# A change to a kernel

A Trainium2 kernel in raw Bass. Each change is traced through the code before it is run; then its result is given, and at the end why.

## The inputs

From the reference program:

~~~python
kernel_name = 'mk_dlrm_tower_d1_rec_r8_8f3510'
~~~

The reference program's inputs, by name, type and shape:

~~~text
dense_ctx: float32 [1024, 16]
ids: int32 [1024, 32]
tbl_0: float32 [1000, 32]
tbl_1: float32 [125000, 32]
tbl_2: float32 [125000, 32]
tbl_3: float32 [12500, 32]
tbl_4: float32 [12500, 32]
tbl_5: float32 [1000, 32]
tbl_6: float32 [1000, 32]
tbl_7: float32 [1250, 32]
tbl_8: float32 [12500, 32]
tbl_9: float32 [12500, 32]
tbl_10: float32 [12500, 32]
tbl_11: float32 [1000, 32]
tbl_12: float32 [12500, 32]
tbl_13: float32 [1000, 32]
tbl_14: float32 [1000, 32]
tbl_15: float32 [12500, 32]
tbl_16: float32 [125000, 32]
tbl_17: float32 [1250, 32]
tbl_18: float32 [125000, 32]
tbl_19: float32 [1250, 32]
tbl_20: float32 [1250, 32]
tbl_21: float32 [12500, 32]
tbl_22: float32 [1000, 32]
tbl_23: float32 [12500, 32]
tbl_24: float32 [1000, 32]
tbl_25: float32 [1250, 32]
tbl_26: float32 [125000, 32]
tbl_27: float32 [1000, 32]
tbl_28: float32 [125000, 32]
tbl_29: float32 [1250, 32]
tbl_30: float32 [1250, 32]
tbl_31: float32 [1250, 32]
W_top1: float32 [272, 512]
b_top1: float32 [512]
W_top2: float32 [512, 256]
b_top2: float32 [256]
W_top3: float32 [256, 1]
L0_rec_filter_0: float32 [1, 1024, 128]
L0_rec_filter_1: float32 [1, 4096, 128]
~~~

## The kernel

This version passes the check below. Lines that stand in the diff are not repeated here, as marked.

~~~python
from contextlib import ExitStack
import numpy as np
import concourse.bass as bass
from concourse import mybir
ALU = mybir.AluOpType
ACT = mybir.ActivationFunctionType
AX = mybir.AxisListType
F32 = mybir.dt.float32
F32R = mybir.dt.float32r
I32 = mybir.dt.int32
P = 128
B, F, D, N = 1024, 32, 32, 128
GROUPS = B // P
CPG = 8
DPC = D // CPG
COLS = DPC * P
CHUNKS = GROUPS * CPG
# ... lines 18 to 32 stand in the diff
    if s < HEAD:
        return s + PER - HEAD
    k, j = divmod(s - HEAD, PER)
    return j + 2 if k == LAST else j
def decode(s):
    j = place(s)
# ... lines 39 to 89 stand in the diff
        zsum = sb("zsum", [P, 2, B])
        wt1_sb = sb("wt1_sb", [P, 2, H1])
        wt1d_sb = sb("wt1d_sb", [DENSE, H1])
        wt2_sb = sb("wt2_sb", [P, H1 // P, H2])
        wt3_sb = sb("wt3_sb", [P, H2 // P])
        bt1_sb = sb("bt1_sb", [P, H1 // P])
# ... lines 96 to 110 stand in the diff
        y_sb = ring[0:1, 6 * 512:8 * 512]
        ids_in, f1_in, f0_in, const_in, tower_in = (
# ... lines 113 to 141 stand in the diff
            sp.dma_start(wt3_sb[:], wt3).then_inc(tower_in, 16)
# ... lines 143 to 148 stand in the diff
        @block.gpsimd
        def _(pool):
            def load_ids(g):
                nc.gpsimd.tensor_copy(ids_now[:], ids_sb[:, g, :] if isinstance(g, int)
                                      else ids_sb[:, bass.ds(g, 1), :].rearrange("p a f -> p (a f)")
                                      ).then_inc(ids_ready, 1)
                pool.wait_ge(ids_ready, g + 1)
            def gather(f):
# ... lines 157 to 188 stand in the diff
                        gather(f)
            pool.wait_ge(ids_in, 16)
# ... lines 191 to 225 stand in the diff
            def store_e4(c):
                act.wait_ge(e4_spread, c + 1)
                nc.scalar.activation(e4[:], misc[:], ACT.Copy).then_inc(e4_ready, 1)
            def round_16(c):
                act.wait_ge(p16_ready, c + 1)
                if not (isinstance(c, int) and c == 0):
                    act.wait_ge(acc0_done, c)
# ... lines 233 to 280 stand in the diff
            relu_c0(0, 0)
            for s in range(2, HEAD):
                round_step(s, static)
                if s == 3:
                    store_est(1, 1)
                if s == 5:
                    store_e4(1)
            with act.Fori(0, (CHUNKS - 2) // 2) as i:
                iteration(0, i)
# ... lines 290 to 302 stand in the diff
                    if half:
                        act.wait_ge(y_sum, 1)
                    nc.scalar.activation(h2[:, m], acc1[:, m], ACT.Relu,
                                         bias=bt2_sb[:, m:m + 1]).then_inc(h2_ready, 1)
                act.wait_ge(y_sum, half + 1)
                nc.scalar.activation(y_sb[:, 512 * half:512 * (half + 1)], acc0[0:1, :],
                                     ACT.Copy).then_inc(y_ready, 1)
        @block.vector
        def _(dve):
            def product(s, n):
                layer, c, item = decode(s)
# ... lines 314 to 339 stand in the diff
                    dve.wait_ge(x16_ready, c)
                nc.vector.tensor_tensor(p16[:], misc[:], e4[:], ALU.mult).then_inc(p16_ready, 1)
            def lo_16(c):
                dve.wait_ge(x16_hi, c + 1)
                nc.vector.tensor_tensor(x16[F:2 * F], p16[F:2 * F], x16[F:2 * F].bitcast(F32),
                                        ALU.subtract).then_inc(x16_ready, 1)
            def zslice(layer, g):
# ... lines 347 to 356 stand in the diff
                z = zslice(1, g)
                nc.vector.scalar_tensor_tensor(out=z, in0=acc1[:, parity], scalar=0.0, in1=z,
                                               op0=ALU.max, op1=ALU.add).then_inc(z1_added, 1)
            def iteration(k, base=None):
# ... lines 361 to 382 stand in the diff
            dve.wait_ge(split_hi, 1)
            nc.vector.tensor_tensor(f16[2 * F:3 * F], w0a_raw[2 * F:3 * F, 4, :],
                                    f16[2 * F:3 * F].bitcast(F32), ALU.subtract).then_inc(split_lo, 1)
            nc.vector.memset(f16[3 * F:4 * F].bitcast(F32), 0.0).then_inc(split_lo, 1)
            dve.wait_ge(split_hi, 2)
            nc.vector.tensor_tensor(f0l[:], w0a_raw[:, 0:4, :], f0h[:].bitcast(F32),
                                    ALU.subtract).then_inc(split_lo, 1)
            dve.wait_ge(split_hi, 3)
            nc.vector.tensor_tensor(f1l[:], w1_raw, f1h[:].bitcast(F32),
                                    ALU.subtract).then_inc(split_lo, 1)
            dve.wait_ge(consts_ready, 2)
# ... lines 394 to 410 stand in the diff
                iteration(1, i)
# ... lines 412 to 419 stand in the diff
            for half in range(2):
                for layer in range(2):
                    gs = slice(half * GROUPS // 2, (half + 1) * GROUPS // 2)
                    nc.vector.tensor_reduce(
                        zsum[:, layer, 512 * half:512 * (half + 1)].rearrange("p (g b) -> p g b", b=P),
                        zacc[:, layer, gs, :].rearrange("p g (d b) -> p g b d", b=P),
                        AX.X, ALU.add).then_inc(z_ready, 1)
        @block.tensor
# ... lines 428 to 464 stand in the diff
                pe.matmul(acc0[:], f16[:], x16[:], start=False, stop=True).then_inc(acc0_done, 1)
            def turn(c):
                pe.wait_ge(staged, c + 1)
# ... lines 468 to 474 stand in the diff
                pe.wait_ge(est_ready, c + 1)
                pe.matmul(misc[:], shift[:, 5], est[:, parity], start=True,
                          stop=True).then_inc(e4_spread, 1)
# ... lines 478 to 484 stand in the diff
                    products(s, n)
# ... lines 486 to 503 stand in the diff
            products(1, static)
            products_16(0)
            for s in range(2, 2 + AHEAD):
                spread_step(s, static)
            for s in range(2, HEAD):
                if s == 3:
                    turn(1)
                if s == 5:
                    spread_e4(1, 1)
                spread_step(s + AHEAD, static)
                products(s, static)
            with pe.Fori(0, (CHUNKS - 2) // 2) as i:
                iteration(0, i)
# ... lines 517 to 523 stand in the diff
                for m in range(H1 // P):
# ... lines 525 to 531 stand in the diff
                              stop=True).then_inc(h1_sum, 1)
                for m in range(H2 // P):
                    if half:
                        pe.wait_ge(h2_ready, m + 1)
                    for t in range(H1 // P):
                        if m == 0:
                            pe.wait_ge(h1_ready, 4 * half + t + 1)
                        mm = pe.matmul(acc1[:, m], wt2_sb[:, t, m * P:(m + 1) * P], h1[:, t],
                                       start=(t == 0), stop=(t == H1 // P - 1))
                    mm.then_inc(h2_sum, 1)
                if half:
                    pe.wait_ge(y_ready, 1)
                for t in range(H2 // P):
                    pe.wait_ge(h2_ready, 2 * half + t + 1)
                    mm = pe.matmul(acc0[0:1, :], wt3_sb[:, t:t + 1], h2[:, t],
# ... lines 547 to 562 stand in the diff
    from concourse.bass_utils import run_bass_kernel_spmd
    x = {k: np.asarray(v) for k, v in inputs.items()}
    f0 = x["L0_rec_filter_0"][0].reshape(F, F, N)
    f = np.arange(F)
    w0a = np.zeros((P, 5, N), np.float32)
    w0b = np.zeros((P, 4, N), np.float32)
    for s in range(16):
        r = slice((s % 4) * F, (s % 4 + 1) * F)
        w0a[r, s // 4] = f0[f, (f + s) % F]
        if s:
# ... lines 573 to 579 stand in the diff
        "dense_t": np.ascontiguousarray(x["dense_ctx"].T),
        "wt1": x["W_top1"][:2 * N], "wt1d": x["W_top1"][2 * N:], "wt2": x["W_top2"],
        "wt3": np.ascontiguousarray(x["W_top3"].reshape(H2 // P, P).T),
        "bt1": np.ascontiguousarray(x["b_top1"].reshape(H1 // P, P).T),
        "bt2": np.ascontiguousarray(x["b_top2"].reshape(H2 // P, P).T),
    }
    arrays = {f"in_{k}": np.ascontiguousarray(v) for k, v in arrays.items()}
    nc = bacc.Bacc("TRN2", target_bir_lowering=False, num_devices=1)
    ap = {k: nc.dram_tensor(k, v.shape, mybir.dt.from_np(v.dtype), kind="ExternalInput").ap()
          for k, v in arrays.items()}
    out = nc.dram_tensor("out", (B,), F32, kind="ExternalOutput").ap()
    build(nc, [ap[f"in_tbl_{i}"] for i in range(F)], ap["in_ids"], ap["in_w0a"], ap["in_w0b"],
          ap["in_w1"], ap["in_consts"], ap["in_dense_t"], ap["in_wt1"], ap["in_wt1d"], ap["in_wt2"],
          ap["in_wt3"], ap["in_bt1"], ap["in_bt2"], out)
    r = run_bass_kernel_spmd(nc, [arrays], core_ids=[0])
    return r.results[0]["out"].reshape(B, 1)
~~~

## The check

Each version is built for the chip and then run in the instruction-level simulator with its race detector on. The run must end, and the outputs must be finite and agree with the reference within bounds. A version can fail by a data race, a semaphore race, a deadlock, NaN or inf, wrong values, a read of memory that it has not written, or a refusal by the build. The simulator fills memory that was never written with NaN and refuses most reads of bytes that still belong to an earlier tile.

## Change 1, to the kernel above

~~~diff
--- before.py
+++ after.py
@@ -18,15 +18,18 @@
 LAST = CHUNKS - 1
 TILES0 = 4
 DENSE, H1, H2 = 16, 512, 256
-PAIRS = F // 2
-HALF = PAIRS // 2
+HPT, MPT = 4, 32
+HG, MG = F // HPT, N // MPT
+PAIRS = HG * MG // 2
+EARLY, LATE = 4, 12
 PER = 2 + PAIRS
-HEAD = 2 + HALF
+HEAD = 2 + EARLY
 STEPS = CHUNKS * PER
 AHEAD = 4
 DELTA = 2
-SPREADS, PRODS, HIS, LOS = 2, 4, 6, 4
-DVE_SUBS = (1, 4, 6, 9, 12, 14, 17)
+BANKS, PRODS, HIS, LOS = 4, 6, 4, 4
+POOL, DVE, FULL = range(3)
+KIND = [{"P": POOL, "D": DVE, "F": FULL}[x] for x in "PDPFPFPDFPPFPDFPFP"]
 def place(s):
     if s < 2:
         return s
@@ -39,51 +42,73 @@
     k = -1 if s < HEAD else (s - HEAD) // PER
     if j < 2:
         return 0, k + 1, j
-    if j < 2 + HALF:
-        return 1, k, j - 2 + HALF
-    return 1, k + 1, j - 2 - HALF
-def on_dve(s):
-    return place(s) in DVE_SUBS
-DVE_PER = len(DVE_SUBS)
-POOL_PER = PER - DVE_PER
-DVE_BEFORE = [0]
+    if j < 2 + LATE:
+        return 1, k, j - 2 + EARLY
+    return 1, k + 1, j - 2 - LATE
+def kind(s):
+    return KIND[place(s)]
+BEFORE = [[0, 0, 0]]
 for _s in range(STEPS):
-    DVE_BEFORE.append(DVE_BEFORE[-1] + on_dve(_s))
-def dve_before(s):
-    return DVE_BEFORE[s]
-def pool_before(s):
-    return s - DVE_BEFORE[s]
+    BEFORE.append([c + (kind(_s) == x) for x, c in enumerate(BEFORE[-1])])
+RATE = [KIND.count(x) for x in range(3)]
+SPLIT_RATE = RATE[POOL] + RATE[DVE]
+def before(s, x):
+    return BEFORE[s][x]
+def split_before(s):
+    return BEFORE[s][POOL] + BEFORE[s][DVE]
+def split_step(i):
+    s = i
+    while split_before(s + 1) <= i:
+        s += 1
+    return s
+BANK, FREED = [], []
+_last, _n = {}, 0
+for _s in range(STEPS):
+    _layer, _, _item = decode(_s)
+    _w = 2 if _layer == 0 else 1
+    if _layer == 1 and _item % 2:
+        BANK.append(BANK[-1])
+        FREED.append(None)
+    else:
+        BANK.append(_n % BANKS)
+        FREED.append(max((_last.get((_n + x) % BANKS, -1) for x in range(_w))))
+        _n += _w
+    for _x in range(_w):
+        _last[BANK[-1] + _x] = _s
 def last_step(chunk):
-    return HEAD + PER * chunk + (1 if chunk < LAST else -1) + HALF
+    return HEAD + PER * chunk + (1 if chunk < LAST else -1) + LATE
+FULL_ITEMS = [(j - 2 + EARLY if j < 2 + LATE else j - 2 - LATE) for j in range(2, PER) if KIND[j] == FULL]
 def build(nc, tables, ids, w0a, w0b, w1, consts, dense_t, wt1, wt1d, wt2, wt3, bt1, bt2, out):
     with ExitStack() as ctx:
         def sb(name, shape, dt=F32):
             return ctx.enter_context(nc.sbuf_tensor(name, shape, dt))
         def sem(name):
             return ctx.enter_context(nc.semaphore(name))
-        spread = ctx.enter_context(nc.psum_tensor("spread", [P, SPREADS, 2, COLS], F32))
+        espread = ctx.enter_context(nc.psum_tensor("espread", [P, BANKS, COLS], F32))
         acc1 = ctx.enter_context(nc.psum_tensor("acc1", [P, 2, COLS], F32))
         acc0 = ctx.enter_context(nc.psum_tensor("acc0", [P, COLS], F32))
         misc = ctx.enter_context(nc.psum_tensor("misc", [P, COLS], F32))
         prod = sb("prod", [P, PRODS, 2, COLS])
         hi = sb("hi", [P, HIS, 2, COLS], F32R)
         lo = sb("lo", [P, LOS, 2, COLS], F32R)
-        f1h = sb("f1h", [P, F, N], F32R)
-        f1l = sb("f1l", [P, F, N], F32R)
+        f1h = sb("f1h", [P, HG * MG, N], F32R)
+        f1l = sb("f1l", [P, HG * MG, N], F32R)
+        f1 = sb("f1", [P, len(FULL_ITEMS), 2, N])
         f0h = sb("f0h", [P, TILES0, N], F32R)
         f0l = sb("f0l", [P, TILES0, N], F32R)
         f16 = sb("f16", [P, N], F32R)
-        pick = sb("pick", [P, F, P], F32R)
+        pick = sb("pick", [P, HG, P], F32R)
         shift = sb("shift", [P, 6, P], F32R)
         ident = sb("ident", [P, P])
         ids_sb = sb("ids_sb", [P, GROUPS, F], I32)
         ids_now = sb("ids_now", [P, F], I32)
         rows = sb("rows", [P, F, D])
-        emb = sb("emb", [P, 2 * CPG, DPC, 2 * F], F32R)
-        stage = sb("stage", [P, DPC, 2, 2 * F])
+        emb = sb("emb", [P, 2, F, D])
+        stage = sb("stage", [P, DPC, 4, F], F32R)
         est = sb("est", [P, 2, COLS], F32R)
         e4 = sb("e4", [P, COLS])
-        c0 = sb("c0", [P, 2, COLS])
+        c0 = sb("c0", [P, COLS])
+        cspread = sb("cspread", [P, 2, MG, COLS])
         p16 = sb("p16", [P, COLS])
         x16 = sb("x16", [P, COLS], F32R)
         zacc = sb("zacc", [P, 2, GROUPS, COLS])
@@ -96,15 +121,15 @@
         bt2_sb = sb("bt2_sb", [P, H2 // P])
         dense_sb = sb("dense_sb", [DENSE, B])
         raw = zacc[:].rearrange("p a g c -> p (a g c)")
-        w1_raw = raw[:, 0:F * N].rearrange("p (h n) -> p h n", n=N)
+        w1_raw = raw[:, 0:HG * MG * N].rearrange("p (t n) -> p t n", n=N)
         at = F * N
         w0a_raw = raw[:, at:at + 5 * N].rearrange("p (t n) -> p t n", n=N)
         at += 5 * N
         w0b_raw = raw[:, at:at + 4 * N].rearrange("p (t n) -> p t n", n=N)
         at += 4 * N
-        pick_raw = raw[:, at:at + F]
-        at += F
-        shift_raw = raw[:, at:at + 6 * P].rearrange("p (t n) -> p t n", n=P)
+        const_raw = raw[:, at:at + (HG + 6) * P]
+        pick_raw = const_raw[:, 0:HG * P].rearrange("p (t n) -> p t n", n=P)
+        shift_raw = const_raw[:, HG * P:].rearrange("p (t n) -> p t n", n=P)
         ring = prod[:].rearrange("p a b c -> p (a b c)")
         h1 = ring[:, 0:4 * 512].rearrange("p (m c) -> p m c", c=512)
         h2 = ring[:, 4 * 512:6 * 512].rearrange("p (m c) -> p m c", c=512)
@@ -113,29 +138,38 @@
             sem(x) for x in ("ids_in", "f1_in", "f0_in", "const_in", "tower_in"))
         split_hi, f0_sum, split_lo, consts_ready, cleared = (
             sem(x) for x in ("split_hi", "f0_sum", "split_lo", "consts_ready", "cleared"))
-        ids_ready, gathered, emb_hi, emb_ready = (
-            sem(x) for x in ("ids_ready", "gathered", "emb_hi", "emb_ready"))
-        staged, turned, est_ready, e4_spread, e4_ready = (
-            sem(x) for x in ("staged", "turned", "est_ready", "e4_spread", "e4_ready"))
+        ids_ready, gathered, emb_ready = (sem(x) for x in ("ids_ready", "gathered", "emb_ready"))
+        stage_zero, stage_hi, staged, turned, est_ready, e4_spread, e4_ready = (
+            sem(x) for x in ("stage_zero", "stage_hi", "staged", "turned", "est_ready", "e4_spread", "e4_ready"))
         spread_ready, prod_ready, hi_ready, lo_pool, lo_dve, step_done = (
             sem(x) for x in ("spread_ready", "prod_ready", "hi_ready", "lo_pool", "lo_dve", "step_done"))
         s16_spread, p16_ready, x16_hi, x16_ready, acc0_done, c0_ready = (
             sem(x) for x in ("s16_spread", "p16_ready", "x16_hi", "x16_ready", "acc0_done", "c0_ready"))
+        cspread_in = [sem("cspread_in_even"), sem("cspread_in_odd")]
         z0_added, z1_added, z_ready = (sem(x) for x in ("z0_added", "z1_added", "z_ready"))
         h1_sum, h1_ready, h2_sum, h2_ready, y_sum, y_ready, stored = (
             sem(x) for x in ("h1_sum", "h1_ready", "h2_sum", "h2_ready", "y_sum", "y_ready", "stored"))
+        CSPREAD = 16 * MG * HPT
+        TOWER_IN = 16 * (len(FULL_ITEMS) + 7)
         def two(ap):
             return ap.unsqueeze(1).to_broadcast([P, 2, COLS])
+        def emb_chunk(c):
+            g = c // CPG
+            if isinstance(c, int):
+                return emb[:, g % 2, :, c % CPG * DPC:(c % CPG + 1) * DPC].rearrange("p f d -> p d f")
+            return emb[:, bass.ds(g % 2, 1), :, bass.ds((c % CPG) * DPC, DPC)].rearrange(
+                "p a f d -> p d (a f)")
         block = ctx.enter_context(nc.Block())
         @block.sync
         def _(sp):
             sp.dma_start(ids_sb[:], ids.rearrange("(g p) f -> p g f", p=P)).then_inc(ids_in, 16)
-            sp.dma_start(raw[:, F * N + 9 * N:F * N + 9 * N + F + 6 * P],
-                         consts[:, 0:F + 6 * P]).then_inc(const_in, 16)
-            sp.dma_start(ident[:], consts[:, F + 6 * P:]).then_inc(const_in, 16)
+            sp.dma_start(const_raw, consts[:, 0:(HG + 6) * P]).then_inc(const_in, 16)
+            sp.dma_start(ident[:], consts[:, (HG + 6) * P:]).then_inc(const_in, 16)
             sp.dma_start(w0a_raw, w0a).then_inc(f0_in, 16)
             sp.dma_start(w0b_raw, w0b).then_inc(f0_in, 16)
             sp.dma_start(w1_raw, w1).then_inc(f1_in, 16)
+            for i, item in enumerate(FULL_ITEMS):
+                sp.dma_start(f1[:, i], w1[:, 2 * item:2 * item + 2]).then_inc(tower_in, 16)
             sp.dma_start(wt1_sb[:], wt1.rearrange("(t p) n -> p t n", p=P)).then_inc(tower_in, 16)
             sp.dma_start(wt1d_sb[:], wt1d).then_inc(tower_in, 16)
             sp.dma_start(wt2_sb[:], wt2.rearrange("(t p) n -> p t n", p=P)).then_inc(tower_in, 16)
@@ -143,6 +177,17 @@
             sp.dma_start(bt1_sb[:], bt1).then_inc(tower_in, 16)
             sp.dma_start(bt2_sb[:], bt2).then_inc(tower_in, 16)
             sp.dma_start(dense_sb[:], dense_t).then_inc(tower_in, 16)
+            def spread_c0(c, parity):
+                sp.wait_ge(c0_ready, c + 1)
+                for mg in range(MG):
+                    for r in range(HPT):
+                        sp.dma_start(cspread[MPT * r:MPT * (r + 1), parity, mg, :],
+                                     c0[MPT * mg:MPT * (mg + 1), :]).then_inc(cspread_in[parity], 16)
+            spread_c0(0, 0)
+            spread_c0(1, 1)
+            with sp.Fori(0, (CHUNKS - 2) // 2) as i:
+                for c in (2, 3):
+                    spread_c0(i * 2 + c, c % 2)
             sp.wait_ge(y_ready, 2)
             sp.dma_start(out.unsqueeze(0), y_sb).then_inc(stored, 16)
             sp.wait_ge(stored, 16)
@@ -157,32 +202,25 @@
                 nc.gpsimd.indirect_dma_start(
                     rows[:, f, :], None, tables[f],
                     bass.IndirectOffsetOnAxis(ap=ids_now[:, f:f + 1], axis=0)).then_inc(gathered, 16)
-            def split_rows(g, parity, first=False):
+            def keep_rows(g, parity):
                 pool.wait_ge(gathered, (g + 1) * (16 * F))
-                if not first:
+                if not (isinstance(g, int) and g < 2):
                     pool.wait_ge(staged, (g - 1) * CPG)
-                src = rows[:].rearrange("p f d -> p d f")
-                if isinstance(parity, int):
-                    half = emb[:, CPG * parity:CPG * (parity + 1), :, :]
-                else:
-                    half = emb[:, bass.ds(parity * CPG, CPG), :, :]
-                half = half.rearrange("p c d x -> p (c d) x")
-                nc.gpsimd.tensor_copy(half[:, :, 0:F], src).then_inc(emb_hi, 1)
-                pool.wait_ge(emb_hi, g + 1)
-                nc.gpsimd.tensor_tensor(half[:, :, F:2 * F], src, half[:, :, 0:F].bitcast(F32),
-                                        ALU.subtract).then_inc(emb_ready, 1)
-                pool.wait_ge(emb_ready, g + 1)
+                half = emb[:, parity] if isinstance(parity, int) else \
+                    emb[:, bass.ds(parity, 1)].rearrange("p a f d -> p (a f) d")
+                nc.gpsimd.dma_start(half, rows[:]).then_inc(emb_ready, 16)
             def sub(s, base=None, per=0):
                 def n(rate, const):
                     return const if base is None else base * (rate * per) + const
-                pool.wait_ge(hi_ready, n(PER, s + 1))
-                if s >= LOS:
-                    pool.wait_ge(step_done, n(PER, s + 1 - LOS))
-                nc.gpsimd.tensor_tensor(lo[:, s % LOS], prod[:, s % PRODS],
-                                        hi[:, s % HIS].bitcast(F32), ALU.subtract).then_inc(lo_pool, 1)
+                i = split_before(s)
+                pool.wait_ge(hi_ready, n(SPLIT_RATE, i + 1))
+                if i >= LOS:
+                    pool.wait_ge(step_done, n(PER, split_step(i - LOS) + 1))
+                nc.gpsimd.tensor_tensor(lo[:, i % LOS], prod[:, s % PRODS],
+                                        hi[:, i % HIS].bitcast(F32), ALU.subtract).then_inc(lo_pool, 1)
             def iteration(k, fields, base=None, per=0):
-                js = range(HALF if k == LAST else PER)
-                mine = [s for s in (HEAD + k * PER + j for j in js) if not on_dve(s)]
+                js = range(LATE if k == LAST else PER)
+                mine = [s for s in (HEAD + k * PER + j for j in js) if kind(s) == POOL]
                 for i, s in enumerate(mine):
                     sub(s, base, per)
                     for f in fields[len(fields) * i // len(mine):len(fields) * (i + 1) // len(mine)]:
@@ -191,35 +229,33 @@
             load_ids(0)
             for f in range(F):
                 gather(f)
-            split_rows(0, 0, first=True)
+            keep_rows(0, 0)
+            pool.wait_ge(emb_ready, 16)
             load_ids(1)
             for s in range(HEAD):
-                if not on_dve(s):
+                if kind(s) == POOL:
                     sub(s)
-            for k in range(6):
-                iteration(k, range(6 * k, min(6 * k + 6, F)))
-            split_rows(1, 1, first=True)
+            for k in range(5):
+                iteration(k, range(F * k // 5, F * (k + 1) // 5))
+            keep_rows(1, 1)
+            iteration(5, range(0))
             with pool.Fori(0, GROUPS - 2) as i:
+                pool.wait_ge(emb_ready, i * 16 + 32)
                 load_ids(i + 2)
                 for m in range(CPG):
-                    fields = range(5 * m, min(5 * m + 5, F))
-                    iteration(6 + m, fields, i, CPG)
-                split_rows(i + 2, i % 2)
+                    iteration(6 + m, range(F * m // 7, F * (m + 1) // 7) if m < 7 else range(0), i, CPG)
+                    if m == 6:
+                        keep_rows(i + 2, i % 2)
             for k in range(6 + CPG * (GROUPS - 2), CHUNKS):
                 iteration(k, range(0))
         @block.scalar
         def _(act):
-            def stage_chunk(c, ring_at, group):
-                act.wait_ge(emb_ready, group + 1)
-                if not (isinstance(c, int) and c == 0):
+            def stage_chunk(c):
+                static = isinstance(c, int)
+                act.wait_ge(emb_ready, (c // CPG + 1) * 16)
+                if not (static and c == 0):
                     act.wait_ge(turned, c)
-                src = emb[:].bitcast(F32).rearrange("p a d x -> p (a d x)")
-                size = DPC * 2 * F
-                src = (src[:, bass.ds(ring_at * size, size)] if not isinstance(ring_at, int)
-                       else src[:, ring_at * size:(ring_at + 1) * size])
-                src = src.rearrange("p (d x) -> p d x", d=DPC)
-                nc.scalar.activation(stage[:], src.unsqueeze(2).to_broadcast([P, DPC, 2, 2 * F]),
-                                     ACT.Copy).then_inc(staged, 1)
+                nc.scalar.activation(stage[:, :, 0, :], emb_chunk(c), ACT.Copy).then_inc(stage_hi, 1)
             def store_est(c, parity):
                 act.wait_ge(turned, c + 1)
                 nc.scalar.activation(est[:, parity], misc[:], ACT.Copy).then_inc(est_ready, 1)
@@ -233,48 +269,52 @@
                 nc.scalar.activation(x16[:], p16[:], ACT.Copy).then_inc(x16_hi, 1)
             def relu_c0(c, parity, used=None):
                 act.wait_ge(acc0_done, c + 1)
+                if not (isinstance(c, int) and c == 0):
+                    act.wait_ge(z0_added, c + 1)
+                    act.wait_ge(cspread_in[1 - parity], ((c - 1) // 2 + 1) * (16 * MG * HPT))
                 if used is not None:
                     act.wait_ge(prod_ready, used)
-                nc.scalar.activation(c0[:, parity], acc0[:], ACT.Relu).then_inc(c0_ready, 1)
+                nc.scalar.activation(c0[:], acc0[:], ACT.Relu).then_inc(c0_ready, 1)
             def round_step(s, n):
+                if kind(s) == FULL:
+                    return
+                i = split_before(s)
                 act.wait_ge(prod_ready, n(PER, s + 1))
-                if s >= HIS:
-                    act.wait_ge(step_done, n(PER, s + 1 - HIS))
-                nc.scalar.activation(hi[:, s % HIS], prod[:, s % PRODS], ACT.Copy).then_inc(hi_ready, 1)
+                if i >= HIS:
+                    act.wait_ge(step_done, n(PER, split_step(i - HIS) + 1))
+                nc.scalar.activation(hi[:, i % HIS], prod[:, s % PRODS], ACT.Copy).then_inc(hi_ready, 1)
             def iteration(k, base=None):
                 def n(rate, const):
                     return const if base is None else base * (rate * 2) + const
-                for j in range(HALF if k == LAST else PER):
+                for j in range(LATE if k == LAST else PER):
                     s = HEAD + k * PER + j
                     round_step(s, n)
                     j = place(s)
                     if j == 2 and k < LAST:
                         round_16(n(1, k + 1))
-                    if j == 5 and k + 2 < CHUNKS:
-                        c = n(1, k + 2)
-                        stage_chunk(c, c % (2 * CPG), c // CPG)
+                    if j == 7 and k + 2 < CHUNKS:
+                        stage_chunk(n(1, k + 2))
                     if j == 6 and k < LAST:
-                        relu_c0(n(1, k + 1), (k + 1) % 2, n(PER, last_step(k - 1) + 1))
-                    if j == 9 and k + 2 < CHUNKS:
+                        relu_c0(n(1, k + 1), (k + 1) % 2, n(PER, last_step(k - 1) + 1) if k else None)
+                    if j == 12 and k + 2 < CHUNKS:
                         store_est(n(1, k + 2), k % 2)
-                    if j == 12 and k + 2 < CHUNKS:
+                    if j == 15 and k + 2 < CHUNKS:
                         store_e4(n(1, k + 2))
             def static(rate, const):
                 return const
             act.wait_ge(const_in, 32)
             nc.scalar.activation(shift[:], shift_raw, ACT.Copy).then_inc(consts_ready, 1)
-            nc.scalar.activation(pick[:], pick_raw.unsqueeze(2).to_broadcast([P, F, P]),
-                                 ACT.Copy).then_inc(consts_ready, 1)
+            nc.scalar.activation(pick[:], pick_raw, ACT.Copy).then_inc(consts_ready, 1)
             act.wait_ge(f0_in, 32)
             nc.scalar.activation(f16[:], w0a_raw[:, 4, :], ACT.Copy).then_inc(split_hi, 1)
             act.wait_ge(f0_sum, 1)
             nc.scalar.activation(f0h[:], w0a_raw[:, 0:4, :], ACT.Copy).then_inc(split_hi, 1)
             act.wait_ge(f1_in, 16)
             nc.scalar.activation(f1h[:], w1_raw, ACT.Copy).then_inc(split_hi, 1)
-            stage_chunk(0, 0, 0)
+            stage_chunk(0)
             store_est(0, 0)
             store_e4(0)
-            stage_chunk(1, 1, 0)
+            stage_chunk(1)
             round_step(0, static)
             round_step(1, static)
             round_16(0)
@@ -290,13 +330,13 @@
                 iteration(1, i)
             iteration(LAST - 1)
             iteration(LAST)
-            act.wait_ge(tower_in, 16 * 7)
+            act.wait_ge(tower_in, TOWER_IN)
             for half in range(2):
                 for m in range(H1 // P):
                     act.wait_ge(h1_sum, 4 * half + m + 1)
                     if half:
                         act.wait_ge(h2_sum, 2)
-                    nc.scalar.activation(h1[:, m], spread[:, m // 2, m % 2], ACT.Relu,
+                    nc.scalar.activation(h1[:, m], espread[:, m], ACT.Relu,
                                          bias=bt1_sb[:, m:m + 1]).then_inc(h1_ready, 1)
                 for m in range(H2 // P):
                     act.wait_ge(h2_sum, 2 * half + m + 1)
@@ -314,26 +354,33 @@
                 dve.wait_ge(spread_ready, n(PER, s + 1))
                 if s >= PRODS:
                     old = s - PRODS
-                    if on_dve(old):
-                        dve.wait_ge(lo_dve, n(DVE_PER, dve_before(old) + 1))
-                    else:
-                        dve.wait_ge(lo_pool, n(POOL_PER, pool_before(old) + 1))
+                    used, rate = {POOL: (lo_pool, RATE[POOL]), DVE: (lo_dve, RATE[DVE]),
+                                  FULL: (step_done, PER)}[kind(old)]
+                    count = old if kind(old) == FULL else before(old, kind(old))
+                    dve.wait_ge(used, n(rate, count + 1))
                 if layer == 0:
                     if item == 0:
                         dve.wait_ge(e4_ready, n(1, c + 1))
-                    other = e4[:]
+                    a, b = espread[:, BANK[s]:BANK[s] + 2], two(e4[:])
                 else:
                     if item == 0:
-                        dve.wait_ge(c0_ready, n(1, c + 1))
-                    other = c0[:, c % 2]
-                nc.vector.tensor_tensor(prod[:, s % PRODS], spread[:, s % SPREADS], two(other),
-                                        ALU.mult).then_inc(prod_ready, 1)
+                        dve.wait_ge(cspread_in[c % 2], n(CSPREAD // 2, CSPREAD * (c // 2 + 1)))
+                    mg = 2 * (item % 2)
+                    a, b = two(espread[:, BANK[s]]), cspread[:, c % 2, mg:mg + 2]
+                nc.vector.tensor_tensor(prod[:, s % PRODS], a, b, ALU.mult).then_inc(prod_ready, 1)
             def sub(s, n):
-                dve.wait_ge(hi_ready, n(PER, s + 1))
-                if s >= LOS:
-                    dve.wait_ge(step_done, n(PER, s + 1 - LOS))
-                nc.vector.tensor_tensor(lo[:, s % LOS], prod[:, s % PRODS],
-                                        hi[:, s % HIS].bitcast(F32), ALU.subtract).then_inc(lo_dve, 1)
+                if kind(s) != DVE:
+                    return
+                i = split_before(s)
+                dve.wait_ge(hi_ready, n(SPLIT_RATE, i + 1))
+                if i >= LOS:
+                    dve.wait_ge(step_done, n(PER, split_step(i - LOS) + 1))
+                nc.vector.tensor_tensor(lo[:, i % LOS], prod[:, s % PRODS],
+                                        hi[:, i % HIS].bitcast(F32), ALU.subtract).then_inc(lo_dve, 1)
+            def stage_lo(c):
+                dve.wait_ge(stage_hi, c + 1)
+                nc.vector.tensor_tensor(stage[:, :, 1, :], emb_chunk(c), stage[:, :, 0, :].bitcast(F32),
+                                        ALU.subtract).then_inc(staged, 1)
             def product_16(c):
                 dve.wait_ge(s16_spread, c + 1)
                 if not (isinstance(c, int) and c == 0):
@@ -347,10 +394,11 @@
                 if isinstance(g, int):
                     return zacc[:, layer, g, :]
                 return zacc[:, layer, bass.ds(g, 1), :].rearrange("p a c -> p (a c)")
-            def add_z0(c, parity, g):
+            def add_z0(c, g):
+                dve.wait_ge(c0_ready, c + 1)
                 dve.wait_ge(z0_added, c + 1)
                 z = zslice(0, g)
-                nc.vector.tensor_tensor(z, c0[:, parity], z, ALU.add).then_inc(z0_added, 1)
+                nc.vector.tensor_tensor(z, c0[:], z, ALU.add).then_inc(z0_added, 1)
             def add_z1(c, parity, g, done):
                 dve.wait_ge(step_done, done)
                 dve.wait_ge(z1_added, c + 1)
@@ -361,22 +409,24 @@
                 def n(rate, const):
                     return const if base is None else base * (rate * 2) + const
                 c = n(1, k)
-                for j in range(HALF if k == LAST else PER):
+                for j in range(LATE if k == LAST else PER):
                     s = HEAD + k * PER + j
                     product(s, n)
-                    if on_dve(s - DELTA):
-                        sub(s - DELTA, n)
+                    sub(s - DELTA, n)
                     j = place(s)
                     if j == 2 and k < LAST:
                         product_16(n(1, k + 1))
                     if j == 4 and k < LAST:
                         lo_16(n(1, k + 1))
-                    if j == 7:
-                        add_z0(c, k % 2, c // CPG)
-                    if j == 15:
+                    if j == 9 and k < LAST:
+                        add_z0(n(1, k + 1), n(1, k + 1) // CPG)
+                    if j == 11 and k + 2 < CHUNKS:
+                        stage_lo(n(1, k + 2))
+                    if j == 17:
                         add_z1(c, k % 2, c // CPG, n(PER, last_step(k) + 1))
             def static(rate, const):
                 return const
+            nc.vector.memset(stage[:, :, 2:4, :].bitcast(F32), 0.0).then_inc(stage_zero, 1)
             dve.wait_ge(f0_in, 32)
             nc.vector.tensor_tensor(w0a_raw[:, 0:4, :], w0a_raw[:, 0:4, :], w0b_raw,
                                     ALU.add).then_inc(f0_sum, 1)
@@ -394,17 +444,18 @@
             dve.wait_ge(split_lo, 4)
             nc.vector.memset(zacc[:, 0], 0.0).then_inc(z0_added, 1)
             nc.vector.memset(zacc[:, 1], 0.0).then_inc(z1_added, 1)
+            stage_lo(0)
             product(0, static)
             product(1, static)
             product_16(0)
-            if on_dve(0):
-                sub(0, static)
-            if on_dve(1):
-                sub(1, static)
+            sub(0, static)
+            sub(1, static)
             lo_16(0)
+            add_z0(0, 0)
+            stage_lo(1)
             for s in range(2, HEAD):
                 product(s, static)
-                if s - DELTA >= 2 and on_dve(s - DELTA):
+                if s - DELTA >= 2:
                     sub(s - DELTA, static)
             with dve.Fori(0, (CHUNKS - 2) // 2) as i:
                 iteration(0, i)
@@ -412,8 +463,7 @@
             iteration(LAST - 1)
             iteration(LAST)
             for s in range(STEPS - DELTA, STEPS):
-                if on_dve(s):
-                    sub(s, static)
+                sub(s, static)
             add_z1(LAST, LAST % 2, GROUPS - 1, STEPS)
             dve.wait_ge(z0_added, CHUNKS + 1)
             dve.wait_ge(z1_added, CHUNKS + 1)
@@ -428,37 +478,49 @@
         def _(pe):
             def spread_step(s, n):
                 layer, c, item = decode(s)
-                if s >= SPREADS:
-                    pe.wait_ge(prod_ready, n(PER, s + 1 - SPREADS))
+                if FREED[s] is None:
+                    return
+                if FREED[s] >= 0:
+                    pe.wait_ge(prod_ready, n(PER, FREED[s] + 1))
                 if layer == 0 and item == 0:
                     pe.wait_ge(est_ready, n(1, c + 1))
-                for i in range(2):
-                    lhs = shift[:, 2 * item + i] if layer == 0 else pick[:, 2 * item + i]
-                    mm = pe.matmul(spread[:, s % SPREADS, i], lhs, est[:, c % 2], start=True, stop=True)
-                mm.then_inc(spread_ready, 1)
+                if layer == 0:
+                    pe.matmul(espread[:, BANK[s]], shift[:, 2 * item], est[:, c % 2],
+                              start=True, stop=True)
+                    pe.matmul(espread[:, BANK[s] + 1], shift[:, 2 * item + 1], est[:, c % 2],
+                              start=True, stop=True).then_inc(spread_ready, 1)
+                else:
+                    pe.matmul(espread[:, BANK[s]], pick[:, item // 2], est[:, c % 2],
+                              start=True, stop=True).then_inc(spread_ready, 2)
                 if layer == 0 and item == 1:
                     pe.wait_ge(e4_ready, n(1, c + 1))
                     pe.matmul(misc[:], shift[:, 4], est[:, c % 2], start=True,
                               stop=True).then_inc(s16_spread, 1)
             def products(s, n):
                 layer, c, item = decode(s)
-                if on_dve(s):
-                    pe.wait_ge(lo_dve, n(DVE_PER, dve_before(s) + 1))
+                x = kind(s)
+                if x == FULL:
+                    pe.wait_ge(prod_ready, n(PER, s + 1))
                 else:
-                    pe.wait_ge(lo_pool, n(POOL_PER, pool_before(s) + 1))
+                    pe.wait_ge(lo_dve if x == DVE else lo_pool, n(RATE[x], before(s, x) + 1))
                 if layer == 0 and item == 0 and not (s < HEAD):
                     pe.wait_ge(c0_ready, n(1, c))
                 if layer == 1 and item == 0 and not (s < HEAD):
                     pe.wait_ge(z1_added, n(1, c))
                 wh, wl = (f0h, f0l) if layer == 0 else (f1h, f1l)
                 acc = acc0[:] if layer == 0 else acc1[:, c % 2]
+                q = split_before(s)
                 for i in range(2):
                     w = 2 * item + i
-                    h, l = hi[:, s % HIS, i], lo[:, s % LOS, i]
+                    stop = layer == 1 and w == HG * MG - 1
+                    if x == FULL:
+                        mm = pe.matmul(acc, f1[:, FULL_ITEMS.index(item), i], prod[:, s % PRODS, i],
+                                       start=(w == 0), stop=stop)
+                        continue
+                    h, l = hi[:, q % HIS, i], lo[:, q % LOS, i]
                     pe.matmul(acc, wl[:, w], h, start=(w == 0), stop=False)
                     pe.matmul(acc, wh[:, w], l, start=False, stop=False)
-                    mm = pe.matmul(acc, wh[:, w], h, start=False,
-                                   stop=(layer == 1 and w == F - 1))
+                    mm = pe.matmul(acc, wh[:, w], h, start=False, stop=stop)
                 mm.then_inc(step_done, 1)
             def products_16(c):
                 pe.wait_ge(x16_ready, c + 1)
@@ -468,7 +530,7 @@
                 if not (isinstance(c, int) and c == 0):
                     pe.wait_ge(p16_ready, c)
                 for d in range(DPC):
-                    src = stage[:, d].rearrange("p r x -> p (r x)")
+                    src = stage[:, d].bitcast(F32).rearrange("p r x -> p (r x)")
                     t = pe.transpose(misc[:, d * P:(d + 1) * P], src, ident[:])
                 t.then_inc(turned, 1)
             def spread_e4(c, parity):
@@ -478,7 +540,7 @@
             def iteration(k, base=None):
                 def n(rate, const):
                     return const if base is None else base * (rate * 2) + const
-                for j in range(HALF if k == LAST else PER):
+                for j in range(LATE if k == LAST else PER):
                     s = HEAD + k * PER + j
                     if s + AHEAD < STEPS:
                         spread_step(s + AHEAD, n)
@@ -486,18 +548,20 @@
                     j = place(s)
                     if j == 2 and k < LAST:
                         products_16(n(1, k + 1))
-                    if j == 5 and k + 2 < CHUNKS:
+                    if j == 8 and k + 2 < CHUNKS:
                         turn(n(1, k + 2))
-                    if j == 8 and k + 2 < CHUNKS:
+                    if j == 11 and k + 2 < CHUNKS:
                         spread_e4(n(1, k + 2), k % 2)
             def static(rate, const):
                 return const
             pe.wait_ge(const_in, 32)
             pe.wait_ge(consts_ready, 2)
+            pe.wait_ge(stage_zero, 1)
             turn(0)
             spread_e4(0, 0)
             spread_step(0, static)
             spread_step(1, static)
+            pe.wait_ge(tower_in, TOWER_IN)
             pe.wait_ge(split_hi, 3)
             pe.wait_ge(split_lo, 4)
             products(0, static)
@@ -517,7 +581,7 @@
                 iteration(1, i)
             iteration(LAST - 1)
             iteration(LAST)
-            pe.wait_ge(tower_in, 16 * 7)
+            pe.wait_ge(tower_in, TOWER_IN)
             for half in range(2):
                 cols = slice(512 * half, 512 * (half + 1))
                 pe.wait_ge(z_ready, 2 * half + 2)
@@ -525,7 +589,7 @@
                     ms = slice(m * P, (m + 1) * P)
                     if half:
                         pe.wait_ge(h1_ready, m + 1)
-                    o = spread[:, m // 2, m % 2]
+                    o = espread[:, m]
                     pe.matmul(o, wt1_sb[:, 0, ms], zsum[:, 0, cols], start=True, stop=False)
                     pe.matmul(o, wt1_sb[:, 1, ms], zsum[:, 1, cols], start=False, stop=False)
                     pe.matmul(o, wt1d_sb[:, ms], dense_sb[:, cols], start=False,
@@ -547,16 +611,14 @@
                                    start=(t == 0), stop=(t == H2 // P - 1))
                 mm.then_inc(y_sum, 1)
 def layout_constants():
-    k = np.arange(P)
-    out = np.zeros((P, F + 7 * P), np.float32)
-    half = k < 2 * F
-    out[:, :F] = (k[:, None] % F == np.arange(F)[None, :]) & half[:, None]
-    col = np.arange(P)
-    for t in range(6):
-        s = 4 * t + col // F if t < 4 else np.full(P, 16 if t == 4 else 0)
-        src = (col % F + s) % F
-        out[:, F + t * P:F + (t + 1) * P] = (k[:, None] % F == src[None, :]) & half[:, None]
-    out[:, F + 6 * P:] = np.eye(P)
+    k, col = np.arange(P), np.arange(P)
+    takes = [HPT * hg + col // MPT for hg in range(HG)]
+    takes += [(col % F + 4 * t + col // F) % F for t in range(TILES0)]
+    takes += [(col % F + 16) % F, col % F]
+    out = np.zeros((P, (HG + 7) * P), np.float32)
+    for t, f in enumerate(takes):
+        out[:, t * P:(t + 1) * P] = (k[:, None] % F == f[None, :]) & (k[:, None] < 2 * F)
+    out[:, (HG + 6) * P:] = np.eye(P)
     return out
 def kernel(**inputs):
     import concourse.bacc as bacc
@@ -573,7 +635,8 @@
             w0b[r, s // 4] = f0[(f + s) % F, f]
     for r in range(4):
         w0a[r * F:(r + 1) * F, 4] = f0[f, (f + 16) % F]
-    w1 = np.ascontiguousarray(x["L0_rec_filter_1"][0].reshape(F, N, N).transpose(1, 0, 2))
+    w1 = x["L0_rec_filter_1"][0].reshape(HG, HPT, MG, MPT, N).transpose(1, 3, 0, 2, 4)
+    w1 = w1.reshape(P, HG * MG, N)
     arrays = {f"tbl_{i}": x[f"tbl_{i}"] for i in range(F)}
     arrays |= {
         "ids": x["ids"], "w0a": w0a, "w0b": w0b, "w1": w1, "consts": layout_constants(),
~~~

### Trace

1. Hunks in order.
 - Constants: HPT, MPT, HG, MG, PAIRS = 16, EARLY = 4, LATE = 12, PER = 18, `HEAD = 2 + EARLY` = 6; BANKS 4, PRODS 6, HIS 4, LOS 4; the KIND string. AHEAD = 4 is context.
 - Helpers: decode with LATE, kind, BEFORE, split_step, BANK/FREED, last_step, FULL_ITEMS.
 - Buffers: espread, f1, emb, stage, single c0, cspread; zacc's raw views; new semaphores stage_zero, stage_hi, cspread_in.
 - sync: f1 loads, spread_c0 DMAs. gpsimd: keep_rows by DMA, sub by split index.
 - scalar: stage_chunk writes hi only, relu_c0 waits, round_step skips FULL.
 - vector: product, sub, stage_lo, add_z0 moved.
 - tensor: spread_step by bank, products with FULL, moved turn and spread_e4, a wait on tower_in.
 - Host: layout_constants and the w1 layout.

2. Schedule numbers. KIND has 18 letters: P at 0,2,4,6,9,10,12,15,17 (9), D at 1,7,13 (3), F at 3,5,8,11,14,16 (6). The split rate is 12. STEPS = 64·18 = 1152 = 6 + 63·18 + 12, so the last chunk's 12 steps close the count. Layer 0 (places 0 and 1) is P, D, never FULL. Two loop iterations hold 36 steps (36 % 6 = 0) and 24 splits (24 % 4 = 0), so static slots repeat correctly.

3. Space. SBUF per partition: prod 24576, hi and lo 32768, f1h and f1l 32768, f1 6144, f0h and f0l 4096, f16 512, pick 4096, shift 3072, ident 512, ids 1152, rows 4096, emb 8192, stage 2048, est 4096, e4 2048, c0 2048, cspread 16384, p16 and x16 4096, zacc 32768, zsum 8192, wt1 4096, wt1d 2048, wt2 4096, dense 4096, small ones 32. The sum is 208096 bytes against about 212992 usable (the Trainium skill's SBUF page gives ≈208 KiB), so it fits. raw uses 4096 + 1152 + 1792 = 7040 of 8192 floats. PSUM is 4 + 2 + 1 + 1 = 8 banks.

4. Does the emb path race? keep_rows(g) waits for `gathered` and `staged` ≥ (g-1)·8; the next overwrite of rows follows `pool.wait_ge(emb_ready, i * 16 + 32)`. For i = 0 that is 32, both earlier DMAs. Only one such DMA is in flight, so the counts are unambiguous.

5. Does relu_c0 lose a needed wait? `if k else None` drops `used` for every even chunk in the Fori, since k is 0 there. cspread[1] could then be overwritten early. However, round_step at place 6 (P) runs just before on the same engine and waits for prod_ready of its own step, later than last_step(k-1). c0 itself is covered by z0_added ≥ c+1 and by cspread_in of the previous chunk at a multiple of 256. No hazard is left.

6. Layer 1 values: w1 becomes [hpt·32 + mpt, hg·4 + mg, n]; w = 2·item + i gives hg = item // 2 and mg = 2·(item % 2) + i, matching `pick[:, item // 2]` and cspread's mg slice. shift indices 4 and 5 match the order of `takes`.

7. Is est overwritten while picks still read it? turn(k+2) sits at j = 8, after spread_step for j = 12 (item 14, shared by item 15). All of chunk k's picks precede it on the tensor queue.

8. `.then_inc(spread_ready, 2)`: the sum after an even item is s+2, which serves the waits s+1 and s+2. The Trainium skill's overview says compute semaphores step by 1; whether the builder refuses 2 is not settled by the printed lines.

9. The tensor prologue. HEAD fell from 10 to 6, yet the prologue loop stays as printed (old line 504 maps by +64 and old line 517 maps to 581, also +64, so nothing between changed):
 `for s in range(2, HEAD):` / `if s == 3: turn(1)` / `if s == 5: spread_e4(1, 1)` / `spread_step(s + AHEAD, static)` / `products(s, static)`.
 Is the first trip safe? At s = 2 it calls spread_step(6). place(6): divmod(0, 18) = (0, 0), so j = 0; decode gives layer 0, chunk k+1 = 1, item 0. FREED[6]: s = 0 takes banks 0,1, s = 1 banks 2,3, s = 2,3 bank 0, s = 4,5 bank 1, s = 6 banks 2,3. FREED is 1, so prod_ready ≥ 2 is waited for, which products 0 and 1 meet.

10. Next line in that call: `if layer == 0 and item == 0: pe.wait_ge(est_ready, n(1, c + 1))`, that is est_ready ≥ 2. Who raises it? Only store_est, once per chunk. store_est(0, 0) makes it 1. store_est(1, 1) runs on scalar in its s == 3 trip and begins with `act.wait_ge(turned, c + 1)`, turned ≥ 2. turned is raised only by `t.then_inc(turned, 1)` in turn. turn(0) made it 1; turn(1) is issued by the tensor engine at s == 3, after the s == 2 trip.

11. So the tensor queue at s = 2 waits for est_ready = 2, scalar waits for turned = 2, and turned = 2 lies behind the blocked wait. Could another path supply it? stage_chunk(1) and stage_lo(1) come earlier and only feed `staged`; neither touches turned or est_ready. With the old HEAD of 10, chunk 1's first spread was step 10, called at s = 6 after turn(1), so the order held there.

12. A second cycle follows even beyond that: at s = 3, spread_step(7) is layer 0, chunk 1, item 1 and waits for e4_ready ≥ 2, while spread_e4(1, 1) comes at s == 5.

13. Does anything fail before it? Up to there turn(0) waits for stage_zero and staged 1; stage_lo(0) runs after the zacc memsets. products(0) waits for tower_in = 16·13 = 208, which the 6 + 7 loads supply. products_16(0) needs x16_ready 1 from lo_16(0), whose chain runs without chunk 1. add_z0(0, 0) is fed by relu_c0(0, 0). All of these advance.

14. Steady state for comparison: at j = 14 the tensor engine needs est_ready k+3, fed by turn at j = 8 and store_est at j = 12; that order works. Only the prologue was left at its old positions.

15. Ranking: the cycle of steps 10 and 11 holds on every schedule, at the first prologue trip. The increment of 2 is only an open question. The forecast is a deadlock of the tensor and scalar engines.

Verdict before the run: it deadlocks (chance of passing: 3 in 100).

### Result

The version deadlocked.

~~~text
DeadlockException: Deadlock detected!
simulate(): machine quiescent with 21 timeline(s) still parked — deadlock:
  Core 0: PE waits for ACT, ACT waits for PE.
  The program has branches, so an instruction said to be still to come may never run.
  Core 0: PE is stuck at I-2401 (Matmult, kernel.py:488): est_ready (Sem117) is 1 and must be >= 2. ACT I-1464 (Activation, kernel.py:261) would add 1, but ACT is stuck at it; 2 more instructions would add to it.
  Core 0: ACT is stuck at I-1464 (Activation, kernel.py:261): turned (Sem116) is 1 and must be >=
~~~

## Trying a fix

Steps 9 to 11 found it: PE's I-2401 wants est_ready 2 and has 1, ACT's I-1464 wants `turned` 2 (number cut off) and has 1. `turn(1)` must move to s == 2; step 12's `spread_e4(1, 1)` must precede `spread_step(7)`, hence s == 3.

~~~diff
--- before.py
+++ after.py
@@ -571,7 +571,7 @@
                 spread_step(s, static)
             for s in range(2, HEAD):
+                if s == 2:
+                    turn(1)
                 if s == 3:
-                    turn(1)
-                if s == 5:
                     spread_e4(1, 1)
                 spread_step(s + AHEAD, static)
~~~

`turn(1)` needs staged 2, which follows `products_16(0)`, and p16_ready 1; neither depends on later PE work. Spreads 2 to 5 are already issued, so ACT reaches `store_est(1, 1)` and then `store_e4(1)`, and DVE reaches prod_ready 6 for `spread_step(7)`. `misc` keeps its turn, est, e4 order. Remaining risks are a hidden race in the new banks or c0 DMAs, or wrong values, none found in the printed counts. Chance of passing: 86 in 100.

The patched version passed the check.

The run confirms that the new positions end the deadlock and that nothing hidden behind it fails the check; the patched version was not run on a chip. The patch cures the fault and gives up no part of the change; PE only meets the chunk 1 waits before `products(2, static)` and `products(3, static)`. "`turn(1)` must move to s == 2" is too strong: directly after `products_16(0)` would also do.

## Why change 1 failed

A wait cannot be met when the increment it needs depends on an instruction issued later on the same blocked queue. The rule comes from the code's in-order queues; the Trainium skill's page on hangs lists unsatisfiable semaphore waits as a cause, so a chip would hang too (not run). Before the change, the longer prologue protected these lines: chunk 1 began at step 10, which the look-ahead reached only after `turn(1)` and `spread_e4(1, 1)`.

The trace in hindsight. Steps 9 to 11 decided it.

Step 3 is false in its total: "The sum is 208096 bytes". The listed items add to 208032; the space conclusion stands.

Step 5 is false where it says "drops `used` for every even chunk". With k = 0 in the Fori, `relu_c0` handles chunk 2i + 1, an odd one. Its closing argument holds: place 6 is step 18k + 12, later than last_step(k-1) = 18k + 1.

Step 12's second cycle holds by the code, and the patched version removes it by moving `spread_e4(1, 1)` to s == 3; no run showed it alone. The patched version keeps the increment of 2 and passes, which settles step 8's doubt for the build. Step 9's inference about the lines at `turn(1)` and `spread_e4(1, 1)` is confirmed, since the patch applied to them as quoted.

To carry over. When a change shortens a software pipeline's prologue but keeps its look-ahead, recompute on each prologue trip which chunk `s + AHEAD` decodes to, and follow every increment that it waits for back through the queues involved. The chain must not need an instruction that stands behind the wait on the waiting queue.
